# A change to a kernel

A Trainium2 kernel in raw Bass. Each change is traced through the code before it is run; then its result is given, and at the end why.

## The inputs

The reference program's inputs, by name, type and shape:

~~~text
x: float32 [3125, 128]
src: int32 [103125]
dst: int32 [103125]
edge_attr_16: float32 [103125, 16]
edge_weight: float32 [103125]
L0_gnn_W_enc: float32 [128, 128]
L0_gnn_b_enc: float32 [128]
L0_gnn_bn_gamma: float32 [128]
L0_gnn_bn_beta: float32 [128]
L0_gnn_bn_mean: float32 [128]
L0_gnn_bn_var: float32 [128]
L0_gnn_W1: float32 [128, 128]
L0_gnn_b1: float32 [128]
L0_gnn_W2: float32 [128, 128]
L0_gnn_b2: float32 [128]
L1_gnn_W_neigh: float32 [128, 128]
L1_gnn_W_self: float32 [128, 128]
L1_gnn_b_self: float32 [128]
L2_gnn_weights: float32 [5, 128, 128]
L2_gnn_biases: float32 [5, 128]
L2_gnn_edge_ws: float32 [5, 128, 16]
L2_gnn_edge_bs: float32 [5, 128]
L3_gnn_W: float32 [128, 128]
L3_gnn_edge_w: float32 [16, 128]
L3_gnn_b: float32 [128]
~~~

## The kernel

This version passes the check below. Parts that the changes do not touch are left out, as marked.

~~~python
from contextlib import ExitStack
import concourse.bass as bass
from concourse import mybir
import numpy as np
F32 = mybir.dt.float32
BF16 = mybir.dt.bfloat16
FP8 = mybir.dt.float8e4
I32 = mybir.dt.int32
ALU = mybir.AluOpType
ACT = mybir.ActivationFunctionType
AX = mybir.AxisListType
P = 128
N = 3125
NT = -(-N // P)
NP = NT * P
NLAST = N - (NT - 1) * P
E = 103125
EC = E // P
ET = EC + 1
ELAST = E - P * EC
EK = 16
EPS = 1e-5
SLOTS = 64
ROWS = E // SLOTS + 2
PAIRS = (NT + 1) // 2
COLS = PAIRS * P
CB = 8
CA_COUNT = 1
CA_WEIGHT = 2
CG = 16
CLAST = -(-NLAST // (2 * CG)) * 2 * CG
NGRP = ((PAIRS - 1) * P + CLAST) // CG
NBAT = NGRP * CG // CB
U = 8
NU = -(-ET // U)
ELU = E - (NU - 1) * U * P
WIN = 76
UB = 15
USTEP = 31
WOFF = 22
CH = 4
CHUNKS = [(c, min(CH, NT - c)) for c in range(0, NT, CH)]
GROUPS = [slice(a, b) for a, b in ((0, 1), (1, 3), (3, 7), (7, 13), (13, 19), (19, NT))]
NSG = len(GROUPS)
PK = EK + 2
GT = 5
NG = NT // GT
DUMP = NP
LN_STAGES = (2, 3, 8)
NONE, WEIGHT, ATTR, PROD = range(4)
def quick_constants():
    c = np.zeros((P, 4 * P), np.float32)
    c[:, 0:P] = np.eye(P)
    c[:, P:2 * P] = 1.0
    c[:, 2 * P:3 * P] = np.arange(P)[None, :]
    c[:, 3 * P:4 * P] = np.triu(np.ones((P, P)), 1)
    base = np.zeros((1, NU * U), np.float32)
    base[0] = np.repeat(USTEP * np.arange(NU) - WOFF, U)
    return {"c_quick": c, "c_base": base}
def dense_items():
    out = []
    for st, who in (("enc", "act"), ("gcn1", "act"), ("gcn2", "dve"), ("self", "dve")):
        out += [(st, c, w, who) for c, w in CHUNKS]
    out += [("neigh", 2 * q, min(2, NT - 2 * q), "dve") for q in range(PAIRS)]
    for l in range(5):
        out += [(f"edge{l}", c, w, "act" if l < 4 else "dve") for c, w in CHUNKS]
    out += [("last", c, w, "act") for c, w in CHUNKS]
    return out
def quick_program(nc, a, out, verdict, sems):
    with ExitStack() as ctx:
        def sb(name, shape, dt=F32):
            return ctx.enter_context(nc.sbuf_tensor("quick_" + name, shape, dt))
        def sem(name):
            return sems.enter_context(nc.semaphore("quick_" + name))
        const = sb("const", [P, 4 * P])
        ident, ones, iota, below = (const[:, i * P:(i + 1) * P] for i in range(4))
        A8 = sb("A8", [P, NT, NP], FP8)
        X = sb("X", [P, NT, P])
        T = sb("T", [P, NT, P])
        T3 = sb("T3", [P, NT, 3, P], BF16)
        PTc = sb("PTc", [P, 2, CH * P])
        W = sb("W", [P, 11, P])
        WEDGE = sb("WEDGE", [EK + 3, 5, P])
        big = sb("big", [P, 4 * NT * P])
        hot_low = sb("hot_low", [P, 2, CB * P], BF16)
        hot_high = sb("hot_high", [P, 2, 4, CB * NT], BF16)
        iota_b = sb("iota_b", [P, P], BF16)
        ident_b = sb("ident_b", [P, P], BF16)
        src_e = sb("src_e", [P, NU * U], I32)
        rel_e = sb("rel_e", [P, NU * U])
        dis_e = sb("dis_e", [P, NU * U])
        deg = sb("deg", [P, 10, NT])
        offs = sb("offs", [P, 8, NT])
        row_i = sb("row_i", [P, 3, NT], I32)
        stats = sb("stats", [P, NT, 6])
        mv = sb("mv", [P, NT, 2])
        sd = sb("sd", [P, 2, NT])
        flags = sb("flags", [P, 8 + NT])
        idx = sb("idx", [P, 3, U], I32)
        got = sb("got", [P, 3, U])
        zero_b = sb("zero_b", [1, 512], BF16)
        ones_b = sb("ones_b", [P, 1], BF16)
        root = sb("root", [P, 2, NT])
        DEG_IN, DEG_OUT1, DIS, DIS2, INV, DISSQ, DIS2SQ, SQ, SQ2, IN1 = range(10)
        work = A8[:, :, :].rearrange("p j n -> p (j n)")[:, 0:16 * NT * P].bitcast(F32)
        RAW = work[:, 0:2 * NT * P].bitcast(I32).rearrange("p (j s) -> p j s", j=NT)
        RAW_W = work[:, 0:2 * NT * P].rearrange("p (j s) -> p j s", j=NT)[:, :, 2 * SLOTS:4 * SLOTS]
        M1 = work[:, 2 * NT * P:3 * NT * P].rearrange("p (j s) -> p j s", j=NT)
        M2 = work[:, 3 * NT * P:4 * NT * P].rearrange("p (j s) -> p j s", j=NT)
        hist_hot = big[:, 0:3 * U * WIN // 2].bitcast(BF16).rearrange("p (b t w) -> p b t w", b=3, t=U)
        WRAW = big[:, 3800:4056].rearrange("p (b f) -> p b f", b=2)
        EWR = big[:, 4056:4136].rearrange("p (l k) -> p l k", l=5)
        rows = big[:, 4500:4500 + 4 * P].rearrange("p (r f) -> p r f", r=4)
        dst_p = big[:, 5050:5050 + ET].bitcast(I32)
        dst_n = big[:, 5860:5860 + ET].bitcast(I32)
        not_less = big[:, 6670:6670 + ET]
        count_row = big[0:1, 7500:7500 + NP]
        pos_i = big[0:NU, 1000:1000 + 2 * U * P].bitcast(I32).rearrange("p (a c) -> p a c", a=2)
        pos_f = T[0:NU, 0:2 * U, :].rearrange("p (a g) c -> p a (g c)", a=2)
        base = dis_e
        flat = T3[:, :, :, :].rearrange("p a b c -> p (a b c)")[:, 0:5 * 2 * PAIRS * SLOTS].rearrange(
            "p (k j s) -> p k j s", k=5, j=2 * PAIRS)
        wlists = T3[:, :, :, :].rearrange("p a b c -> p (a b c)")[:, 0:5 * COLS].rearrange("p (k m) -> p k m", k=5)
        t3_rest = T3[:, :, :, :].rearrange("p a b c -> p (a b c)")[:, 5 * COLS:]
        n_low = CA_WEIGHT * COLS // CB
        minus_low = t3_rest[:, 0:2 * n_low].bitcast(F32)
        squares = t3_rest[:, 2 * n_low:2 * n_low + CA_WEIGHT * P]
        lists = big[:, 0:5 * COLS // 2].bitcast(BF16).rearrange("p (k m) -> p k m", k=5)
        zero_i = big[0:3, 4200:4200 + 4 * SLOTS].bitcast(I32)
        bias = big[0:1, 11800:11800 + 4 * P].rearrange("p (r f) -> p r f", r=4)
        root_bn = big[:, 11284:11284 + 2 * P].rearrange("p (r f) -> p r f", r=2)
        bn = big[:, 10900:10900 + 3 * P].rearrange("p (r f) -> p r f", r=3)
        sq_row = big[0:1, 4500:4500 + NP]
        scratch = big[:, 7700:7700 + NP].bitcast(BF16).rearrange("p (b n) -> p b n", b=2)
        AW = big[:, :].rearrange("p (b j c) -> p b j c", b=4, j=NT)
        AUG = big[0:EK + 3, 0:NP]
        ea_u = big[:, NP:NP + 3 * P].rearrange("p (b t k) -> p b t k", b=3, t=U)
        eas = big[:, NP + 400:NP + 400 + 3 * 136].rearrange("p (b t k) -> p b t k", b=3, t=U)
        hot_d = big[:, NP + 900:NP + 900 + 3 * U * WIN].rearrange("p (b t w) -> p b t w", b=3, t=U)
        G = big[:, 2 * NP:2 * NP + 3 * U * P].rearrange("p (b t f) -> p b t f", b=3, t=U)
        EWB = big[:, 3 * NP:3 * NP + U * P].rearrange("p (t f) -> p t f", t=U)
        ea_t = big[:, 3 * NP + U * P:3 * NP + (U + 3) * P].rearrange("p (b c) -> p b c", b=3)
        b3_row = big[:, 3 * NP + 1500:3 * NP + 1500 + P]
        sum_t = T[:, :, :].rearrange("p j f -> p (j f)")
        ps = ctx.enter_context(nc.psum_tensor("quick_ps", [P, 8, 512], F32))
        psb = ps[:, :, :].rearrange("p b c -> p (b c)").bitcast(BF16).rearrange("p (b c) -> p b c", b=8)
        rows_d = nc.dram_tensor("quick_rows", [ROWS, 4 * SLOTS], I32).ap()
        dis_d = nc.dram_tensor("quick_dis", [NP, 1], F32).ap()
        roots_d = nc.dram_tensor("quick_roots", [3, NP], F32).ap()
        table_d = nc.dram_tensor("quick_table", [NP, P], F32).ap()
        wlist_d = nc.dram_tensor("quick_wlist", [P, 5, COLS], BF16).ap()
        loaded = sem("loaded")
        filled = sem("filled")
        pads_in = sem("pads_in")
        table_in = sem("table_in")
        pos_in = sem("pos_in")
        dst_in = sem("dst_in")
        pos_ready = sem("pos_ready")
        pos_turned = sem("pos_turned")
        turned_taken = sem("turned_taken")
        hist_ready = sem("hist_ready")
        hist_used = sem("hist_used")
        row_counted = sem("row_counted")
        ptr_ready = sem("ptr_ready")
        ptr_go = sem("ptr_go")
        w_turned = sem("w_turned")
        root_asked = sem("root_asked")
        root_done = sem("root_done")
        dve_done = sem("dve_done")
        rows_ready = sem("rows_ready")
        lists_in = sem("lists_in")
        flat_ready = sem("flat_ready")
        turn_ready = sem("turn_ready")
        turn_taken = sem("turn_taken")
        wl_out = sem("wl_out")
        wl_in = sem("wl_in")
        lows_ready = sem("lows_ready")
        squared = sem("squared")
        low_ready = sem("low_ready")
        high_ready = sem("high_ready")
        hot_ready = sem("hot_ready")
        hot_used = sem("hot_used")
        grp_free = sem("grp_free")
        adj_ready = sem("adj_ready")
# ... lines 185 to 190 left out
        dis_out = sem("dis_out")
        row_in = sem("row_in")
        p_ready = sem("p_ready")
        pt_ready = sem("pt_ready")
# ... lines 195 to 202 left out
        ea_taken = sem("ea_taken")
        dis_e_ready = sem("dis_e_ready")
        eas_ready = sem("eas_ready")
        unit_used = sem("unit_used")
# ... lines 207 to 226 left out
        ea_in = [sem(f"ea_in{r}") for r in range(3)]
        dis_got = [sem(f"dis_got{r}") for r in range(3)]
        rows_got = [sem(f"rows_got{r}") for r in range(3)]
        items = dense_items()
        NI = len(items)
# ... lines 232 to 236 left out
        def z_taken(k):
            who = items[k][3]
            return {"act": z_free_act, "dve": z_free_dve}[who], sum(i[3] == who for i in items[:k + 1])
        def before(k):
            return max((i for i in range(k) if place[i] % 2 == place[k] % 2), default=None)
        STAGES = list(first_item)
        SPLITS = ["gcn1", "gcn2", "edge0", "edge1", "edge2", "edge3", "edge4"]
        SOURCE = {"gcn1": "enc", "gcn2": "gcn1", "edge0": "neigh", "edge1": "edge0", "edge2": "edge1",
                  "edge3": "edge2", "edge4": "edge3"}
        def p_bank(k):
            return ps[:, place[k] % 2, :]
        def z_bank(k):
            return ps[:, 2 + place[k] % 2, :]
        def tiles_done_act(st):
            return sum(item_count[s] for s in STAGES[:STAGES.index(st) + 1] if items[first_item[s]][3] == "act")
        LOADED = [0]
        block = ctx.enter_context(nc.Block())
        @block.sync
        def _(sp):
            def load(dst, src, arrived=loaded):
                LOADED[0] += arrived is loaded
                return sp.dma_start(dst, src).then_inc(arrived, 16)
# ... lines 259 to 269 left out
            load(X[0:NLAST, NT - 1, :], a["x"][(NT - 1) * P:N, :])
            for i, n in enumerate(("L0_gnn_W_enc", "L0_gnn_W1", "L0_gnn_W2")):
                load(W[:, i, :], a[n])
            load(W[:, 4:9, :], a["L2_gnn_weights"].rearrange("l a b -> a l b"))
            load(W[:, 9, :], a["L3_gnn_W"])
            load(WRAW[:, 0, :], a["L1_gnn_W_neigh"])
            load(WRAW[:, 1, :], a["L1_gnn_W_self"])
            load(EWR[:, :, :], a["L2_gnn_edge_ws"].rearrange("l d e -> d l e"))
            load(WEDGE[EK:EK + 1, :, :], a["L2_gnn_edge_bs"].rearrange("(o l) d -> o l d", o=1))
            load(WEDGE[EK + 1:EK + 2, :, :], a["L2_gnn_biases"].rearrange("(o l) d -> o l d", o=1))
            load(WEDGE[EK + 2:EK + 3, :, :], a["L2_gnn_edge_bs"].rearrange("(o l) d -> o l d", o=1))
            for i, n in enumerate(("L0_gnn_b_enc", "L0_gnn_b1", "L0_gnn_b2", "L1_gnn_b_self")):
                load(bias[:, i, :], a[n].rearrange("(o d) -> o d", o=1))
            for i, n in enumerate(("L0_gnn_bn_gamma", "L0_gnn_bn_beta", "L0_gnn_bn_mean", "L0_gnn_bn_var")):
                load(rows[:, i, :], a[n].rearrange("(o d) -> o d", o=1).broadcast_to([P, P]))
            n_full = E // SLOTS
            rest = E - n_full * SLOTS
            src_d = a["src"]
            w_d = a["edge_weight"].bitcast(I32)
            load(rows_d[n_full - 1:ROWS, :], zero_i[:, :], pads_in)
            sp.wait_ge(pads_in, 16)
            for col, d in ((0, src_d), (2 * SLOTS, w_d)):
                load(rows_d[0:n_full, col:col + SLOTS], d[0:n_full * SLOTS].rearrange("(r s) -> r s", s=SLOTS), table_in)
                load(rows_d[0:n_full - 1, col + SLOTS:col + 2 * SLOTS],
                     d[SLOTS:n_full * SLOTS].rearrange("(r s) -> r s", s=SLOTS), table_in)
                tail = d[n_full * SLOTS:E].rearrange("(o s) -> o s", o=1)
                load(rows_d[n_full:n_full + 1, col:col + rest], tail, table_in)
                load(rows_d[n_full - 1:n_full, col + SLOTS:col + SLOTS + rest], tail, table_in)
            sp.wait_ge(sq_out, 1)
            sp.dma_start(roots_d[0:1, :].rearrange("o (j p) -> p (o j)", p=P), deg[:, SQ, :],
                         allow_slow_non_contiguous=True).then_inc(sq_in, 16)
            sp.wait_ge(sq_in, 16)
            sp.wait_ge(turn_taken, 10)
            sp.dma_start(sq_row, roots_d[0:1, :]).then_inc(sq_in, 16)
            sp.dma_start(wlist_d[:, :, :], lists[:, :, :]).then_inc(wl_out, 16)
            sp.wait_ge(dis_out, 1)
            sp.dma_start(dis_d.rearrange("(j p) o -> p (j o)", p=P), deg[:, DIS2, :],
                         allow_slow_non_contiguous=True).then_inc(row_in, 16)
            sp.dma_start(roots_d[1:2, :].rearrange("o (j p) -> p (o j)", p=P), deg[:, SQ2, :],
                         allow_slow_non_contiguous=True).then_inc(row_in, 16)
            sp.dma_start(roots_d[2:3, :].rearrange("o (j p) -> p (o j)", p=P), deg[:, DIS2, :],
                         allow_slow_non_contiguous=True).then_inc(row_in, 16)
            sp.wait_ge(p_ready, first_item["gcn2"] + item_count["gcn2"])
            sp.wait_ge(wl_out, 16)
            sp.dma_start(wlists[:, :, :], wlist_d[:, :, :]).then_inc(wl_in, 16)
            sp.wait_ge(p_ready, first_item["neigh"] + item_count["neigh"])
            sp.wait_ge(row_in, 48)
            sp.dma_start(AUG[EK + 1:EK + 3, :], roots_d[1:3, :]).then_inc(aug_rows, 16)
            sp.dma_start(b3_row, a["L3_gnn_b"].rearrange("(o d) -> o d", o=1).broadcast_to([P, P])).then_inc(aug_rows, 16)
            ea_d = a["edge_attr_16"]
            def unit(u, r, taken):
                sp.wait_ge(ea_taken, taken)
                sp.dma_start(ea_u[:, r, :, :], ea_d[bass.ds(u * (U * P), U * P), :].rearrange(
                    "(p t) k -> p t k", p=P)).then_inc(ea_in[r], 16)
            def all_units(base):
                with sp.Fori(0, NU // 3) as i:
                    for r in range(3):
                        unit(i * 3 + r, r, i * 3 + (r + 1 + base))
                unit(NU - 2, 0, NU - 2 + 1 + base)
                sp.wait_ge(ea_taken, NU + base)
                first, full = (NU - 1) * U * P, ELU // U
                sp.dma_start(ea_u[0:full, 1, :, :], ea_d[first:first + full * U, :].rearrange(
                    "(p t) k -> p t k", t=U)).then_inc(ea_in[1], 16)
                sp.dma_start(ea_u[full:full + 1, 1, 0:ELU - full * U, :], ea_d[first + full * U:E, :].rearrange(
                    "(p t) k -> p t k", p=1)).then_inc(ea_in[1], 16)
            all_units(0)
            sp.wait_ge(ewb_zero, 1)
            for t in range(U):
                sp.dma_start(EWB[t * EK:(t + 1) * EK, t, :], a["L3_gnn_edge_w"]).then_inc(ewb_zero, 16)
            for k in range(first_item["last"], NI):
                c, w = items[k][1:3]
                sp.wait_ge(*z_taken(k))
                sp.dma_start(table_d[c * P:(c + w) * P, :].rearrange("(j p) f -> p j f", p=P),
                             T[:, c:c + w, :]).then_inc(xw_out, 16)
# ... lines 344 to 349 left out
            sp.wait_ge(stored, 32)
        def wide(ap, n):
            return ap.unsqueeze(2).broadcast_to([ap.shape[0], ap.shape[1], n])
        def windows():
            step, over = USTEP * UB, WIN - USTEP
            copies, adds = [], []
            for b in range(-(-NU // UB)):
                lo = over if b else WOFF
                hi = min(step + over, NP - (step * b - WOFF))
                copies.append((b, lo, hi, step * b - WOFF + lo))
                if b:
                    adds.append((b, 0, over, step * b - WOFF))
            return copies, adds
        @block.gpsimd
        def _(pool):
            turns = [0]
            def fetch(k, r, u, out_of, table, arrived):
                pool.tensor_copy(idx[:, r, :], src_e[:, bass.ds(u * U, U)]).then_inc(pool_turn, 1)
                pool.wait_ge(pool_turn, k)
                gather(r, out_of, table, arrived)
            def gather(r, out_of, table, arrived):
                pool.sem_inc(scr, 1)
                for t in range(U):
                    pool.indirect_dma_start(out=out_of(r, t), out_offset=None, in_=table[:, :],
                                            in_offset=bass.IndirectOffsetOnAxis(ap=idx[:, r, t:t + 1], axis=0)
                                            ).then_inc(arrived[r], 16)
            pool.wait_ge(rows_ready, 1)
            pool.wait_ge(table_in, 8 * 16)
            for j in range(NT):
                pool.indirect_dma_start(out=RAW[:, j, :], out_offset=None, in_=rows_d[:, :],
                                        in_offset=bass.IndirectOffsetOnAxis(ap=row_i[:, 1, j:j + 1], axis=0)
                                        ).then_inc(lists_in, 16)
            pool.wait_ge(row_in, 48)
            pool.wait_ge(turned_taken, 1)
            def keep(r, u, n):
                pool.wait_ge(dis_got[r], n)
                pool.tensor_copy(dis_e[:, bass.ds(u * U, U)], got[:, r, :]).then_inc(dis_e_ready, 1)
            fetch(1, 0, 0, lambda r, t: got[:, r, t:t + 1], dis_d, dis_got)
            with pool.Fori(0, NU // 3) as i:
                for d in (1, 2, 3):
                    u = i * 3 + d
                    fetch(i * 3 + (d + 1), d % 3, u, lambda r, t: got[:, r, t:t + 1], dis_d, dis_got)
                    keep((d - 1) % 3, i * 3 + (d - 1), i * (16 * U) + 16 * U)
            fetch(NU, (NU - 1) % 3, NU - 1, lambda r, t: got[:, r, t:t + 1], dis_d, dis_got)
            keep((NU - 2) % 3, NU - 2, 16 * U * ((NU - 2) // 3 + 1))
            keep((NU - 1) % 3, NU - 1, 16 * U * ((NU - 1) // 3 + 1))
            pool.wait_ge(xw_out, 16 * item_count["last"])
            def rows_of(r, k):
                pool.wait_ge(gathered_used, k)
                pool.wait_ge(idx_ready, k)
                gather(r, lambda r, t: G[:, r, t, :], table_d, rows_got)
            with pool.Fori(0, NU // 3) as i:
                for r in range(3):
                    rows_of(r, i * 3 + (r + 1))
            rows_of(0, NU - 1)
            rows_of(1, NU)
        @block.vector
        def _(v):
            n = [0]
            def link(ins, wait=True):
                n[0] += 1
                ins.then_inc(dve_done, 1)
                if wait:
                    v.wait_ge(dve_done, n[0])
            tt, ts = v.tensor_tensor, v.tensor_scalar
            link(v.memset(dst_p[:, EC:ET], NP), False)
            link(v.memset(dst_n[:, EC:ET], NP), False)
            link(v.memset(pos_i[96:NU, 0, :], 0), False)
            link(v.memset(pos_i[96:NU, 1, :], -1000), False)
            link(v.memset(ones_b[:, :], 1.0), False)
            link(v.memset(zero_i[:, :], 0), False)
            link(v.memset(zero_b[:, :], 0.0), False)
            link(v.memset(deg[:, :, :], 1.0), False)
            link(v.memset(X[:, NT - 1, :], 0.0))
            v.sem_inc(filled, 1)
            v.sem_inc(ea_taken, 3)
            v.wait_ge(pos_in, 6 * 16)
            link(v.tensor_copy(pos_f[:, 1, :], pos_i[:, 1, :]))
            v.sem_inc(pos_ready, 1)
            link(v.tensor_copy(pos_f[:, 0, :], pos_i[:, 0, :]))
            v.sem_inc(pos_ready, 1)
            v.wait_ge(pos_turned, 1)
            def units_of(ap, half):
                return ap.rearrange("p (u t) -> p t u", t=U)[:, 4 * half:4 * half + 4, :]
            def turned(a_i, half):
                return ps[:, 4 + 2 * a_i + half, :].rearrange("p (t u) -> p t u", t=4)[:, :, 0:NU]
# ... lines 436 to 441 left out
            def window_of(to, u):
                return tt(to, iota[:, 0:WIN].unsqueeze(1).broadcast_to([P, U, WIN]),
                          wide(rel_e[:, bass.ds(u * U, U)], WIN), ALU.is_equal)
            def hist_unit(u, r, k):
                v.wait_ge(hist_used, k)
                window_of(hist_hot[:, r, :, :], u).then_inc(hist_ready, 1)
# ... lines 448 to 511 left out
            link(tt(T[:, :, :], T[:, :, :], bn[:, 2:3, :].broadcast_to([P, NT, P]), ALU.add))
            link(tt(T[:, :, :], T[:, :, :], wide(deg[:, DIS, :], P), ALU.mult))
            v.sem_inc(x_ready, 1)
            spread = iota.unsqueeze(1).broadcast_to([P, NT, P])
            link(tt(M1, spread, wide(offs[:, 4, :], P), ALU.is_ge), False)
            link(tt(M2, spread, wide(offs[:, 5, :], P), ALU.is_lt))
            link(tt(M1, M1, M2, ALU.mult))
            v.wait_ge(lists_in, NT * 16)
# ... lines 520 to 537 left out
            def low_hot(b, m, lists, n_c):
                return tt(hot_low[:, b, 0:n_c * P].rearrange("p (c l) -> p c l", c=n_c),
                          iota_b[:, :].unsqueeze(1).broadcast_to([P, n_c, P]),
                          wide(lists[:, 0, bass.ds(m, n_c)], P), ALU.is_equal)
            def high_hot(b, m, lists=lists):
                return tt(hot_high[:, b, 0, :].rearrange("p (c j) -> p c j", c=CB),
                          iota_b[:, 0:NT].unsqueeze(1).broadcast_to([P, CB, NT]),
                          wide(lists[:, 1, bass.ds(m, CB)], NT), ALU.is_equal)
            A8_words = A8[:, :, :].rearrange("p j n -> p (j n)").bitcast(I32).rearrange("p (j n) -> p j n", j=NT)
            link(v.memset(A8_words[:, :, ((NT - 1) * P + CLAST) // 4:], 0))
# ... lines 548 to 562 left out
            def split(st):
                base = SPLITS.index(st) * NSG
                def rest(g):
                    v.wait_ge(hi_ready, base + g + 1)
                    sl = GROUPS[g]
                    tt(T[:, sl, :], T[:, sl, :], T3[:, sl, 0, :], ALU.subtract).then_inc(r_ready, 1)
                def last(g):
                    v.wait_ge(mid_ready, base + g + 1)
                    sl = GROUPS[g]
                    tt(T3[:, sl, 2, :], T[:, sl, :], T3[:, sl, 1, :], ALU.subtract).then_inc(t3_ready, 1)
                for g in range(NSG):
                    rest(g)
                    if g:
                        last(g - 1)
                last(NSG - 1)
            def take(st, scale, tiles=None):
                for k in range(first_item[st], first_item[st] + item_count[st]):
                    if tiles is not None and k != tiles:
                        continue
                    c, w = items[k][1:3]
                    v.wait_ge(z_ready, k + 1)
                    for i in range(w):
                        ins = v.scalar_tensor_tensor(out=X[:, c + i, :], in0=z_bank(k)[:, i * P:(i + 1) * P],
                                                     scalar=deg[:, scale, c + i:c + i + 1], in1=X[:, c + i, :],
                                                     op0=ALU.mult, op1=ALU.add)
                    ins.then_inc(z_free_dve, 1)
                    v.wait_ge(*z_taken(k))
                    stats_of(c, w)
            def stats_of(c, w):
                for i in range(w):
                    ins = v.bn_stats(stats[:, c + i, :], X[:, c + i, :])
                link(ins)
                for i in range(w):
                    ins = v.bn_aggr(mv[:, c + i, :], stats[:, c + i, :])
                link(ins, False)
            roots = [2]
            def norm(out_t):
                v.wait_ge(dve_done, n[0])
                link(ts(root[:, 0, 0:NT], mv[:, :, 1], EPS, None, ALU.add))
                v.sem_inc(root_asked, 1)
                roots[0] += 1
                v.wait_ge(root_done, roots[0])
                link(v.reciprocal(sd[:, 0, :], root[:, 1, 0:NT]))
                for j in range(NT):
                    ins = ts(out_t[:, j, :], X[:, j, :], mv[:, j, 0:1], sd[:, 0, j:j + 1], ALU.subtract, ALU.mult)
                link(ins)
            link(v.reciprocal(deg[:, DIS2SQ, :], deg[:, DEG_OUT1, :]), False)
            v.wait_ge(root_done, 2)
            link(v.tensor_copy(deg[:, SQ2, :], root[:, 1, 0:NT]), False)
            link(v.reciprocal(deg[:, DIS2, :], root[:, 1, 0:NT]))
            v.sem_inc(dis_out, 1)
            split("gcn1")
            for j in range(NT):
                v.wait_ge(sums_in, j + 1)
                v.tensor_reduce(flags[:, 8 + j:9 + j], scratch[:, j % 2, 0:N], AX.X, ALU.max).then_inc(max_free, 1)
            v.wait_ge(max_free, NT)
            split("gcn2")
            take("gcn2", DIS)
            norm(T)
            v.sem_inc(x_ready, 1)
            for k in range(first_item["self"], first_item["self"] + item_count["self"]):
                c, w = items[k][1:3]
                v.wait_ge(z_ready, k + 1)
                tt(X[:, c:c + w, :], z_bank(k)[:, 0:w * P].rearrange("p (t f) -> p t f", t=w), T[:, c:c + w, :],
                   ALU.add).then_inc(z_free_dve, 1)
            v.wait_ge(wl_in, 16)
            done0 = NBAT
            for q in range(PAIRS):
                with v.Fori(0, (CLAST if q == PAIRS - 1 else P) // CB // 2) as i:
                    for b in range(2):
                        at = i * 2 + (b + q * (P // CB))
                        m = (i * 2 + b) * CB + q * P
                        v.wait_ge(hot_used, i * 2 + (b + q * (P // CB) + done0 + 1))
                        high_hot(b, m, wlists).then_inc(high_ready, 1)
                        low_hot(b, m, wlists, CB - CA_WEIGHT)
                        v.wait_ge(high_ready, i * 2 + (b + q * (P // CB) + 1))
                        tt(hot_high[:, b, 1:4, :].rearrange("p k (c j) -> p k c j", c=CB),
                           hot_high[:, b, 0:1, :].rearrange("p k (c j) -> p k c j", c=CB).broadcast_to([P, 3, CB, NT]),
                           wlists[:, 2:5, bass.ds(m, CB)].unsqueeze(3).broadcast_to([P, 3, CB, NT]),
                           ALU.mult).then_inc(hot_ready, 1)
                if q > 1:
                    take("neigh", INV, first_item["neigh"] + q - 2)
            for q in (PAIRS - 2, PAIRS - 1):
                take("neigh", INV, first_item["neigh"] + q)
            norm(X)
            link(tt(T[:, :, :], X[:, :, :], wide(deg[:, DIS2, :], P), ALU.mult))
            v.sem_inc(x_ready, 1)
            v.wait_ge(aug_rows, 32)
            link(v.memset(EWB[:, :, :], 0.0))
            v.sem_inc(ewb_zero, 1)
            def windows_of_unit(u, r):
                return window_of(hot_d[:, r, :, :], u)
            def attr_unit(u, r, k, got_n):
                v.wait_ge(ea_in[r], got_n)
                v.wait_ge(dis_e_ready, k)
                v.wait_ge(unit_used, k)
                tt(eas[:, r, :, 0:EK], ea_u[:, r, :, :], wide(dis_e[:, bass.ds(u * U, U)], EK), ALU.mult).then_inc(ea_taken, 1)
                v.tensor_copy(eas[:, r, :, EK], dis_e[:, bass.ds(u * U, U)])
                windows_of_unit(u, r).then_inc(eas_ready, 1)
            with v.Fori(0, NU // 3) as i:
# ... lines 663 to 674 left out
            for l in range(5):
                split(f"edge{l}")
            take("edge4", DIS2)
            norm(X)
            v.sem_inc(x_ready, 1)
# ... lines 680 to 689 left out
            v.sem_inc(msg_ready, 1)
            v.wait_ge(dis_e_ready, NU)
            for r in range(3):
                v.tensor_copy(idx[:, r, :], src_e[:, r * U:(r + 1) * U]).then_inc(idx_ready, 1)
            def product_unit(u, r, k, k2, got_n, more=True):
                v.wait_ge(gathered_used, k)
                windows_of_unit(u, r).then_inc(hotd_ready, 1)
                v.wait_ge(rows_got[r], got_n)
                if more:
                    v.tensor_copy(idx[:, r, :], src_e[:, bass.ds((u + 3) * U, U)]).then_inc(idx_ready, 1)
                for h in range(2):
                    v.wait_ge(e_ready, k2 + h)
                    sl = G[:, r, 4 * h:4 * h + 4, :]
                    tt(sl, sl, ps[:, 7, :].rearrange("p (t f) -> p t f", t=4), ALU.mult).then_inc(msg_ready, 1)
                    if h == 0:
                        v.sem_inc(ea_taken, 1)
# ... lines 706 to 725 left out
        def _(act):
            def root_of():
                roots[0] += 1
                act.wait_ge(root_asked, roots[0])
                if roots[0] == 1:
                    act.activation(root_bn[:, 1, :], root_bn[:, 0, :], ACT.Sqrt)
                act.activation(root[:, 1, :], root[:, 0, :], ACT.Sqrt).then_inc(root_done, 1)
            def move(k):
                act.wait_ge(p_ready, k + 1)
                if before(k) is not None:
                    act.wait_ge(z_ready, before(k) + 1)
                w = items[k][2] * P
                act.copy(PTc[:, place[k] % 2, 0:w], p_bank(k)[:, 0:w]).then_inc(pt_ready, 1)
# ... lines 739 to 751 left out
            def stage(st, extra=None):
                ks = range(first_item[st], first_item[st] + item_count[st])
                for k in ks:
                    move(k)
                    if items[k][3] == "act" and k > ks[0]:
                        take(k - 1)
                    if extra:
                        extra(k - ks[0])
                if items[ks[-1]][3] == "act":
                    take(ks[-1])
            def split(st):
                base = SPLITS.index(st) * NSG
                src_st = SOURCE[st]
                if src_st == "enc":
                    act.wait_ge(x_ready, 1)
                    act.wait_ge(turn_taken, 10)
                elif src_st == "neigh":
                    act.wait_ge(x_ready, 3)
                else:
                    act.wait_ge(*z_taken(first_item[src_st] + item_count[src_st] - 1))
                for g in range(NSG):
                    sl = GROUPS[g]
                    act.copy(T3[:, sl, 0, :], T[:, sl, :]).then_inc(hi_ready, 1)
                    if g:
                        mid(base, g - 1)
                mid(base, NSG - 1)
            def mid(base, g):
                sl = GROUPS[g]
                act.wait_ge(r_ready, base + g + 1)
                act.copy(T3[:, sl, 1, :], T[:, sl, :]).then_inc(mid_ready, 1)
# ... lines 782 to 791 left out
            def from_group(g, out_a, out_b, **narrow):
                for h, to in enumerate((out_a, out_b)):
                    if to is not None:
                        ins = act.activation(to, ps[:, 4 + 2 * g + h, 0:CG * NT].rearrange("p (c j) -> p j c", c=CG),
                                             ACT.Copy, **narrow)
                ins.then_inc(grp_free, 1)
            def minus_lows(lists, ca):
                theirs = lists[:, 0, :].rearrange("p (m c) -> p m c", c=CB)[:, :, CB - ca:CB]
                lows[0] += 1
                act.activation(minus_low[:, 0:ca * COLS // CB].rearrange("p (m c) -> p m c", c=ca), theirs, ACT.Copy,
                               scale=-1.0).then_inc(lows_ready, 1)
                act.wait_ge(lows_ready, lows[0])
            def low_hots(k, b, m, ca):
                act.wait_ge(hot_used, k + 1)
                act.wait_ge(low_ready, k + 1)
                for c in range(ca):
                    ins = act.activation(squares[:, c * P:(c + 1) * P], iota_b[:, :], ACT.Square,
                                         bias=minus_low[:, bass.ds(m * ca + c, 1)])
                ins.then_inc(squared, 1)
                act.wait_ge(squared, k + 1)
                act.activation(hot_low[:, b, (CB - ca) * P:], squares[:, 0:ca * P], ACT.Relu, bias=ones[:, 0:1],
                               scale=-1.0).then_inc(low_ready, 1)
# ... lines 814 to 821 left out
                second = None if q == PAIRS - 1 else A8[:, :, col + P:col + P + CG]
                for b in range(2 if m + 1 < NGRP else 0):
                    low_hots(2 * m + 2 + b, b, 2 * m + 2 + b, CA_COUNT)
                act.wait_ge(hot_used, 2 * m + 2 + 2)
                from_group(g, A8[:, :, col:col + CG], second, saturate=False)
            root_of()
            split("gcn1")
            def row_copies(i):
                for j in range(4 * i, min(4 * i + 4, NT)):
                    act.wait_ge(adj_ready, NT)
                    if j >= 2:
                        act.wait_ge(max_free, j - 1)
                    act.copy(scratch[:, j % 2, 0:N], A8[:, j, 0:N]).then_inc(sums_in, 1)
            stage("gcn1", row_copies)
            split("gcn2")
            stage("gcn2")
            root_of()
            stage("self")
            act.wait_ge(wl_in, 16)
            k0 = first_item["neigh"]
            act.wait_ge(z_ready, k0)
            def sums_out(q, par, w):
                act.wait_ge(p_ready, q + (k0 + 1))
                act.wait_ge(z_ready, q + (k0 - 1))
                act.copy(PTc[:, par, 0:w * P], p_bank(k0 + par)[:, 0:w * P]).then_inc(pt_ready, 1)
            def pair_out(q, par, follow, last=False):
                n_g = CLAST // CG if last else P // CG
                for g in range(n_g):
                    if follow and g == n_g - 1:
                        sums_out(q - 1, 1 - par, 2)
                    if not (last and g == n_g - 1):
                        for b in range(2):
                            m = q * (P // CB) + (2 * g + 2 + b)
                            low_hots(m + NBAT, b, m, CA_WEIGHT)
                    act.wait_ge(hot_used, q * (P // CB) + (2 * g + 2 + 2 + NBAT))
                    from_group(g % 2, AW[:, 2 * par, :, g * CG:(g + 1) * CG], AW[:, 2 * par + 1, :, g * CG:(g + 1) * CG])
            minus_lows(wlists, CA_WEIGHT)
            low_hots(NBAT, 0, 0, CA_WEIGHT)
            low_hots(NBAT + 1, 1, 1, CA_WEIGHT)
            pair_out(0, 0, False)
            with act.Fori(0, (PAIRS - 1) // 2 - 1) as i:
                pair_out(i * 2 + 1, 1, True)
                pair_out(i * 2 + 2, 0, True)
            pair_out(PAIRS - 2, 1, True)
            pair_out(PAIRS - 1, 0, True, last=True)
            sums_out(PAIRS - 1, 0, NT - 2 * (PAIRS - 1))
            root_of()
            for l in range(5):
                split(f"edge{l}")
                stage(f"edge{l}")
            root_of()
            stage("last")
            def turn_unit(r, k):
                act.wait_ge(et_ready, k)
                act.copy(ea_t[:, r, :], ps[:, 7, 0:P]).then_inc(et_in, 1)
            with act.Fori(0, NU // 3) as i:
                for r in range(3):
                    turn_unit(r, i * 3 + (r + 1))
            turn_unit(0, NU - 1)
            turn_unit(1, NU)
            root_of()
        @block.tensor
        def _(pe):
            mm = pe.matmul
            pe.sem_inc(hist_used, 3)
            pe.sem_inc(hot_used, 2)
            pe.sem_inc(unit_used, 3)
            pe.sem_inc(gathered_used, 3)
            def zero_bank(b):
                return mm(ps[:, b, :], zero_b[0:1, 0:P], zero_b[0:1, :], start=True, stop=False, skip_group_check=True)
            def by_bank(unit):
                for b in range(-(-NU // UB)):
                    m = min(UB, NU - b * UB)
                    with pe.Fori(0, m // 3) as i:
                        for r in range(3):
                            unit(b, i * (3 * USTEP) + r * USTEP, r, i * 3 + (b * UB + r), i)
                    for r in range(m % 3):
                        unit(b, (m // 3 * 3 + r) * USTEP, r, b * UB + m // 3 * 3 + r, None)
# ... lines 900 to 909 left out
            def hist_unit(b, col, r, u, _):
                pe.wait_ge(hist_ready, u + 1)
                for t in range(U):
                    ins = mm(ps[0:1, b, bass.ds(col, WIN)], ones_b[:, :], hist_hot[:, r, t, :],
                             start=False, stop=False, skip_group_check=True)
                ins.then_inc(hist_used, 1)
# ... lines 916 to 952 left out
            def buffers_free(k):
                if before(k) is not None:
                    pe.wait_ge(pt_ready, before(k) + 1)
            def turn(k, src):
                _, c, w, _ = items[k]
                buffers_free(k)
                for i in range(w):
                    ins = pe.transpose(p_bank(k)[:, i * P:(i + 1) * P], src[:, c + i, :], ident)
                ins.then_inc(p_ready, 1)
            def spread(k):
                st, c, w, _ = items[k]
                buffers_free(k)
                for j in range(NT):
                    if place[k] == 0:
                        for g, tiles in enumerate(GROUPS):
                            if tiles.start == j:
                                pe.wait_ge(t3_ready, SPLITS.index(st) * NSG + g + 1)
                    for part in range(3):
                        ins = mm(p_bank(k)[:, 0:w * P], T3[:, j, part, :], A8[:, j, c * P:(c + w) * P],
                                 start=(j == 0 and part == 0), stop=(j == NT - 1 and part == 2))
                ins.then_inc(p_ready, 1)
            def stage(st, fill):
                ks = range(first_item[st], first_item[st] + item_count[st])
                for k in ks:
                    fill(k)
                    if k > ks[0]:
                        product(k - 1)
                product(ks[-1])
            stage("enc", lambda k: turn(k, X))
            for m in range(10):
                k, half = m // 2, m % 2
# ... lines 984 to 1021 left out
            pe.wait_ge(x_ready, 2)
            stage("self", lambda k: turn(k, T))
            k0 = first_item["neigh"]
            def neigh(par, w, js):
                for j in js:
                    for i in range(w):
                        ins = mm(p_bank(k0 + par)[:, i * P:(i + 1) * P], T[:, j, :], AW[:, 2 * par + i, j, :],
                                 start=False, stop=False, skip_group_check=True)
                return ins
            def neigh_start(q, par, last=False):
                pe.wait_ge(grp_free, 2 * NGRP + 2 if last else q * (P // CG) + (NGRP + P // CG + 2))
                pe.wait_ge(pt_ready, q + (k0 - 1))
                zero_bank(par)
            def neigh_product(q, par, w):
                pe.wait_ge(pt_ready, q + (k0 + 1))
                pe.wait_ge(z_free_dve, q + (z_taken(k0 - 1)[1] - 1))
                for i in range(w):
                    ins = mm(z_bank(k0 + par)[:, i * P:(i + 1) * P], PTc[:, par, i * P:(i + 1) * P], W[:, 3, :],
                             start=True, stop=True)
                ins.then_inc(z_ready, 1)
# ... lines 1042 to 1071 left out
            def attr_unit(b, col, r, u, _):
                pe.wait_ge(eas_ready, u + 1)
                for t in range(U):
                    ins = mm(ps[0:EK + 1, b, bass.ds(col, WIN)], eas[:, r, t, :], hot_d[:, r, t, :],
                             start=False, stop=False, skip_group_check=True)
                ins.then_inc(unit_used, 1)
# ... lines 1078 to 1081 left out
            pe.wait_ge(x_ready, 4)
            stage("last", lambda k: turn(k, X))
            pe.wait_ge(flag_go, 1)
            mm(ps[0:1, 4, 0:1], sd[:, 1, 0:1], ones[:, 0:1], start=True, stop=True).then_inc(flag_mm, 1)
# ... lines 1086 to 1091 left out
            def product_unit(b, col, r, u, i):
# ... lines 1093 to 1106 left out
                for t in range(U):
                    if t == 4:
                        pe.wait_ge(msg_ready, u * 2 + 3)
                    ins = mm(ps[:, b, bass.ds(col, WIN)], G[:, r, t, :], hot_d[:, r, t, :],
                             start=False, stop=False, skip_group_check=True)
                ins.then_inc(gathered_used, 1)
# ... lines 1113 to 1118 left out
def steps():
    out = [("turn", "X", "PT"), ("dense", 0)]
    for st, kind, scale, loop in ((1, NONE, "dis", True), (2, NONE, "dis", True)):
        out += [("sum", kind, scale, loop), ("turn", "AG", "PT"), ("dense", st)]
    out += [("turn", "X", "XT"), ("sum", WEIGHT, "inv", False), ("turn", "AG", "PT")]
    out += [("sum", ATTR, "dis2", False), ("turn", "AG", "AUG"), ("dense", 3)]
    for st in range(4, 9):
        out += [("sum", NONE, "dis2", True), ("turn", "AG", "PT"), ("dense", st)]
    out += [("turn", "X", "PT"), ("dense", 9), ("sum", PROD, None, False), ("final",)]
    return out
# ... lines 1129 to 1141 left out
def general_program(nc, a, out, verdict, sems):
    with ExitStack() as ctx:
        def sb(name, shape, dt=F32):
            return ctx.enter_context(nc.sbuf_tensor(name, shape, dt))
        def sem(name):
            return sems.enter_context(nc.semaphore(name))
# ... lines 1148 to 1151 left out
        X = sb("X", [P, NT, P])
        T = sb("T", [P, NT, P])
        AG = sb("AG", [P, NT, P])
        Y = sb("Y", [P, NT, P])
        PT = sb("PT", [P, NP])
        XT = sb("XT", [P, NP])
        AUG = sb("AUG", [P, NP])
        W = sb("W", [P, 11, P])
        WRAW = sb("WRAW", [P, 2, P])
        EWR = sb("EWR", [P, 5, EK])
        WEDGE = sb("WEDGE", [EK + 1, 5, P])
# ... lines 1163 to 1173 left out
        deg = sb("deg", [P, 6, NT])
# ... lines 1175 to 1181 left out
        before = sb("before", [P, P])
# ... lines 1183 to 1195 left out
        z = ctx.enter_context(nc.psum_tensor("z", [P, 2, 2 * 512], F32))
        ps_hist = ctx.enter_context(nc.psum_tensor("ps_hist", [P, 512], F32))
        ps_row = ctx.enter_context(nc.psum_tensor("ps_row", [P, 512], F32))
        ps_mul = ctx.enter_context(nc.psum_tensor("ps_mul", [P, 512], F32))
        ps_sum = ctx.enter_context(nc.psum_tensor("ps_sum", [P, 512], F32))
        table = nc.dram_tensor("table", [NP, P], F32).ap()
        sums = nc.dram_tensor("sums", [NP + P, P], F32).ap()
# ... lines 1203 to 1244 left out
        def free_count(k):
            return sum(f == fills[k] for f in fills[:k + 1])
        z_free = {"act": z_free_act, "dve": z_free_dve}
        def tile(k, i):
            return z[:, k % 2, i * P:(i + 1) * P]
        def region(k):
            return z[:, k % 2, 0:GT * P]
# ... lines 1252 to 1261 left out
        N_LOADS = []
        def wanted(engine):
            return engine.value_load(verdict[0:1, 0:1], min_val=0, max_val=1)
        @block.sync
        def _(sp):
            with sp.If(wanted(sp) == 1):
                def load(dst, src, s=loaded):
                    sp.dma_start(dst, src).then_inc(s, 16)
                    if s is loaded:
                        N_LOADS.append(1)
# ... lines 1272 to 1297 left out
                for s in order:
                    if s[0] == "sum":
# ... lines 1300 to 1306 left out
                        if k:
                            sp.wait_ge(ag_ready, k)
                            sp.wait_ge(z_free_act, ag_turned[k - 1])
                        sp.dma_start(AG[:, :, :], sums[0:NP, :].rearrange("(j p) f -> p j f", p=P)).then_inc(summed, 16)
                        k += 1
                sp.wait_ge(x_ready, 4)
# ... lines 1313 to 1318 left out
        def _(pool):
            with pool.If(wanted(pool) == 1):
                pool.sem_inc(tile_through, 1)
                k = 0
                for s in order:
                    if s[0] != "sum":
                        continue
                    with pool.Fori(0, ET) as t:
# ... lines 1327 to 1329 left out
                        pool.indirect_dma_start(
                            out=gathered[:, :], out_offset=None, in_=table[:, :],
                            in_offset=bass.IndirectOffsetOnAxis(ap=src_col[:, 0:1], axis=0)).then_inc(gather_done[k], 16)
                        pool.wait_ge(joined_ready, t + (k * ET + 1))
                        pool.sem_inc(pool_turn, 1)
                        pool.wait_ge(zeroed, 16 * (k + 1))
                        pool.indirect_dma_start(
                            out=sums[:, :], out_offset=bass.IndirectOffsetOnAxis(ap=row_col[:, 0:1], axis=0),
                            in_=joined[:, :], in_offset=None, compute_op=ALU.add).then_inc(scatter_done[k], 16)
                        pool.wait_ge(scatter_done[k], t * 16 + 16)
# ... lines 1340 to 1342 left out
        TD = 12
        @block.vector
        def _(v):
            with v.If(wanted(v) == 1):
                n = [0]
                def link(ins, wait=True):
                    n[0] += 1
                    ins.then_inc(dve_done, 1)
                    if wait:
                        v.wait_ge(dve_done, n[0])
# ... lines 1353 to 1363 left out
                def histogram(which, slot, base):
# ... lines 1365 to 1368 left out
                    with v.Fori(0, ET // 2) as t2:
                        for b in range(2):
                            t = t2 * 2 + b
                            v.wait_ge(hot_used, t + (base + 1))
                            v.tensor_tensor(hot_low[:, b, :], iota_b[:, :],
                                            low[:, bass.ds(t, 1)].broadcast_to([P, P]), ALU.is_equal)
                            v.tensor_tensor(hot_high[:, b, 0:NT], iota_b[:, 0:NT],
                                            high[:, bass.ds(t, 1)].broadcast_to([P, NT]), ALU.is_equal).then_inc(hot_ready, 1)
                    v.wait_ge(hot_used, base + ET + 2)
                    link(v.tensor_copy(deg[:, slot, :], ps_hist[:, 0:NT]))
# ... lines 1379 to 1400 left out
                def scale_of(name):
                    return {"dis": 2, "dis2": 3, "inv": 4}[name]
                def each_node(kind):
                    return deg[:, scale_of(kind), :].unsqueeze(2).broadcast_to([P, NT, P])
                def norm(k0, out):
                    for g in range(NG):
                        v.wait_ge(z_ready, k0 + g + 1)
                        sl = slice(g * GT, (g + 1) * GT)
                        link(v.tensor_tensor(Y[:, sl, :], region(k0 + g).rearrange("p (t f) -> p t f", t=GT),
                                             X[:, sl, :], ALU.add))
                        v.sem_inc(z_free_dve, 1)
                    norm_rows(out)
# ... lines 1413 to 1434 left out
                for s in order:
# ... lines 1436 to 1456 left out
                    elif s[0] == "sum":
# ... lines 1458 to 1465 left out
                        with v.Fori(0, ET) as t:
                            def done(i):
                                v.wait_ge(dve_done, t * TD + (base + i))
                            v.wait_ge(tile_through, t + (first + 1))
                            v.tensor_copy(src_col[:, :], src_i[:, bass.ds(t, 1)]).then_inc(dve_done, 1)
                            v.tensor_copy(row_f[:, :], dst_f[:, bass.ds(t, 1)]).then_inc(dve_done, 1)
                            v.tensor_copy(pay_col[:, 0:EK], attr[:, bass.ds(t, 1), :].rearrange("p o k -> p (o k)")).then_inc(dve_done, 1)
                            v.tensor_copy(pay_col[:, EK:EK + 1], weight[:, bass.ds(t, 1)]).then_inc(dve_done, 1)
                            done(4)
                            v.tensor_scalar(diag[:, :], ident, row_f[:, 0:1], None, ALU.mult).then_inc(dve_done, 1)
# ... lines 1476 to 1622 left out
def build(nc, a, out):
    with ExitStack() as sems:
        verdict = sems.enter_context(nc.sbuf_tensor("verdict", [1, 1], I32))
        quick_program(nc, a, out, verdict, sems)
        general_program(nc, a, out, verdict, sems)
def host_arrays():
    c_general, c_sel = general_constants()
    return {"c_general": c_general, "c_sel": c_sel, **quick_constants()}
_OUT = "out_0_dram"
def kernel(**inputs):
    import concourse.bacc as bacc
    from concourse.bass_utils import run_bass_kernel_spmd
    nc = bacc.Bacc("TRN2", target_bir_lowering=False, num_devices=1)
    arrays, args = {}, {}
    for name, a in {**inputs, **host_arrays()}.items():
        a = np.ascontiguousarray(a)
        arrays[f"in_{name}_dram"] = a
        args[name] = nc.dram_tensor(f"in_{name}_dram", a.shape, mybir.dt.from_np(a.dtype), kind="ExternalInput").ap()
    out = nc.dram_tensor(_OUT, (N, P), F32, kind="ExternalOutput").ap()
    build(nc, args, out)
    return run_bass_kernel_spmd(nc, [arrays], core_ids=[0]).results[0][_OUT]
~~~

## The check

Each version is built for the chip and then run in the instruction-level simulator with its race detector on. The run must end, and the outputs must be finite and agree with the reference within bounds. A version can fail by a data race, a semaphore race, a deadlock, NaN or inf, wrong values, a read of memory that it has not written, or a refusal by the build. The simulator fills memory that was never written with NaN and refuses most reads of bytes that still belong to an earlier tile.

## Change 1, to the kernel above

~~~diff
--- before.py
+++ after.py
@@ -46,6 +46,7 @@
 GT = 5
 NG = NT // GT
 DUMP = NP
+DW = 16
 LN_STAGES = (2, 3, 8)
 NONE, WEIGHT, ATTR, PROD = range(4)
 def quick_constants():
@@ -97,7 +98,6 @@
         sd = sb("sd", [P, 2, NT])
         flags = sb("flags", [P, 8 + NT])
         idx = sb("idx", [P, 3, U], I32)
-        got = sb("got", [P, 3, U])
         zero_b = sb("zero_b", [1, 512], BF16)
         ones_b = sb("ones_b", [P, 1], BF16)
         root = sb("root", [P, 2, NT])
@@ -126,6 +126,8 @@
         minus_low = t3_rest[:, 0:2 * n_low].bitcast(F32)
         squares = t3_rest[:, 2 * n_low:2 * n_low + CA_WEIGHT * P]
         lists = big[:, 0:5 * COLS // 2].bitcast(BF16).rearrange("p (k m) -> p k m", k=5)
+        got = big[:, 0:3 * U * DW].rearrange("p (r t w) -> p r t w", r=3, t=U)
+        dis_w = big[:, 400:400 + NT * DW].rearrange("p (j w) -> p j w", j=NT)
         zero_i = big[0:3, 4200:4200 + 4 * SLOTS].bitcast(I32)
         bias = big[0:1, 11800:11800 + 4 * P].rearrange("p (r f) -> p r f", r=4)
         root_bn = big[:, 11284:11284 + 2 * P].rearrange("p (r f) -> p r f", r=2)
@@ -145,7 +147,7 @@
         ps = ctx.enter_context(nc.psum_tensor("quick_ps", [P, 8, 512], F32))
         psb = ps[:, :, :].rearrange("p b c -> p (b c)").bitcast(BF16).rearrange("p (b c) -> p b c", b=8)
         rows_d = nc.dram_tensor("quick_rows", [ROWS, 4 * SLOTS], I32).ap()
-        dis_d = nc.dram_tensor("quick_dis", [NP, 1], F32).ap()
+        dis_d = nc.dram_tensor("quick_dis", [NP, DW], F32).ap()
         roots_d = nc.dram_tensor("quick_roots", [3, NP], F32).ap()
         table_d = nc.dram_tensor("quick_table", [NP, P], F32).ap()
         wlist_d = nc.dram_tensor("quick_wlist", [P, 5, COLS], BF16).ap()
@@ -303,8 +305,7 @@
             sp.dma_start(sq_row, roots_d[0:1, :]).then_inc(sq_in, 16)
             sp.dma_start(wlist_d[:, :, :], lists[:, :, :]).then_inc(wl_out, 16)
             sp.wait_ge(dis_out, 1)
-            sp.dma_start(dis_d.rearrange("(j p) o -> p (j o)", p=P), deg[:, DIS2, :],
-                         allow_slow_non_contiguous=True).then_inc(row_in, 16)
+            sp.dma_start(dis_d.rearrange("(j p) o -> p j o", p=P), dis_w[:, :, :]).then_inc(row_in, 16)
             sp.dma_start(roots_d[1:2, :].rearrange("o (j p) -> p (o j)", p=P), deg[:, SQ2, :],
                          allow_slow_non_contiguous=True).then_inc(row_in, 16)
             sp.dma_start(roots_d[2:3, :].rearrange("o (j p) -> p (o j)", p=P), deg[:, DIS2, :],
@@ -383,14 +384,14 @@
             pool.wait_ge(turned_taken, 1)
             def keep(r, u, n):
                 pool.wait_ge(dis_got[r], n)
-                pool.tensor_copy(dis_e[:, bass.ds(u * U, U)], got[:, r, :]).then_inc(dis_e_ready, 1)
-            fetch(1, 0, 0, lambda r, t: got[:, r, t:t + 1], dis_d, dis_got)
+                pool.tensor_copy(dis_e[:, bass.ds(u * U, U)], got[:, r, :, 0]).then_inc(dis_e_ready, 1)
+            fetch(1, 0, 0, lambda r, t: got[:, r, t, :], dis_d, dis_got)
             with pool.Fori(0, NU // 3) as i:
                 for d in (1, 2, 3):
                     u = i * 3 + d
-                    fetch(i * 3 + (d + 1), d % 3, u, lambda r, t: got[:, r, t:t + 1], dis_d, dis_got)
+                    fetch(i * 3 + (d + 1), d % 3, u, lambda r, t: got[:, r, t, :], dis_d, dis_got)
                     keep((d - 1) % 3, i * 3 + (d - 1), i * (16 * U) + 16 * U)
-            fetch(NU, (NU - 1) % 3, NU - 1, lambda r, t: got[:, r, t:t + 1], dis_d, dis_got)
+            fetch(NU, (NU - 1) % 3, NU - 1, lambda r, t: got[:, r, t, :], dis_d, dis_got)
             keep((NU - 2) % 3, NU - 2, 16 * U * ((NU - 2) // 3 + 1))
             keep((NU - 1) % 3, NU - 1, 16 * U * ((NU - 1) // 3 + 1))
             pool.wait_ge(xw_out, 16 * item_count["last"])
@@ -610,6 +611,7 @@
             v.wait_ge(root_done, 2)
             link(v.tensor_copy(deg[:, SQ2, :], root[:, 1, 0:NT]), False)
             link(v.reciprocal(deg[:, DIS2, :], root[:, 1, 0:NT]))
+            link(v.tensor_copy(dis_w[:, :, :], wide(deg[:, DIS2, :], DW)))
             v.sem_inc(dis_out, 1)
             split("gcn1")
             for j in range(NT):
@@ -855,6 +857,7 @@
                             low_hots(m + NBAT, b, m, CA_WEIGHT)
                     act.wait_ge(hot_used, q * (P // CB) + (2 * g + 2 + 2 + NBAT))
                     from_group(g % 2, AW[:, 2 * par, :, g * CG:(g + 1) * CG], AW[:, 2 * par + 1, :, g * CG:(g + 1) * CG])
+            act.wait_ge(dis_e_ready, NU)
             minus_lows(wlists, CA_WEIGHT)
             low_hots(NBAT, 0, 0, CA_WEIGHT)
             low_hots(NBAT + 1, 1, 1, CA_WEIGHT)
~~~

### Trace

1. The hunks, in order.
 - `DW = 16` is a new width.
 - The separate SBUF buffer `got` `[P, 3, U]` is removed.
 - `got = big[:, 0:3 * U * DW]` is `big` columns 0 to 383; `dis_w = big[:, 400:400 + NT * DW]` is columns 400 to 799.
 - `dis_d` grows from `[NP, 1]` to `[NP, DW]` in DRAM.
 - The SP store into `dis_d` now reads `dis_w` instead of `deg[:, DIS2, :]`, still adding 16 to `row_in`.
 - The Pool fetches write `got[:, r, t, :]`, 16 words; `keep` reads `got[:, r, :, 0]`.
 - DVE gains `link(v.tensor_copy(dis_w[:, :, :], wide(deg[:, DIS2, :], DW)))` before `v.sem_inc(dis_out, 1)`.
 - ACT gains `act.wait_ge(dis_e_ready, NU)` before `minus_lows(wlists, CA_WEIGHT)`.

2. Constants. NT = 25, NP = 3200. E = 103125 gives EC = 805, ET = 806, NU = 101. PAIRS = 13, COLS = 1664. `big` has 4 * 25 * 128 = 12800 words per partition.

3. Shapes of the new operands. `dis_w` is [128, 25, 16], and `wide(deg[:, DIS2, :], 16)` is [128, 25, 16] with a step of 0 in the last dim, fp32 in SBUF on DVE. The store's target, `dis_d.rearrange("(j p) o -> p j o", p=P)`, is [128, 25, 16] with contiguous runs of 16 words, so dropping `allow_slow_non_contiguous` leaves a contiguous last dim. Each gather moves a row of 64 bytes into [128, 16]. `got[:, r, :, 0]` is [128, 8] with a step of 16 words, matching `dis_e[:, bass.ds(u * U, U)]`. All of these are well formed. All 16 words of a row hold the same value, so column 0 carries the old value.

4. Is `dis_w` written before it is read? The reciprocal into `deg[:, DIS2, :]` is linked with its wait, the copy is linked with its wait, and only then comes `v.sem_inc(dis_out, 1)`. SP has `sp.wait_ge(dis_out, 1)` before the store. Pool has `pool.wait_ge(row_in, 48)`, the full sum of three DMAs, before the first fetch. That chain is complete.

5. Reuse of the three `got` slots. First trip, i = 0: fetch of unit 0 into slot 0 precedes the loop; d = 1 fetches unit 1 into slot 1 and keeps unit 0 at `dis_got[0]` >= 128; d = 2 fetches unit 2 and keeps unit 1; d = 3 fetches unit 3 into slot 0, after unit 0 was kept. The `keep` copy comes before the `idx` copy of the next fetch, and two fetch waits on `pool_turn` separate it from the slot's refill. Each core can run ahead on its own partitions, but the copies work on the same partitions in and out, and `pool_turn` counts a later instruction that every core finishes after its share of the earlier one. A middle trip, i = 16, keeps units 48, 49 and 50 at 16 * 128 + 128 = 2176. After i = 32 units 0 to 99 have been fetched; the last fetch is unit 100 into slot 1, and the two last keeps raise `dis_e_ready` to 101. Slots and counts close.

6. The late side of `big`: does ACT overwrite `got` while gathers run? The first `from_group` into `AW`, which starts at `big` column 0, comes in `pair_out(0, 0, False)`, after `act.wait_ge(dis_e_ready, NU)`. At 101 every gather and every keep is finished, and the `dis_w` store ended at `row_in` 48. Could this wait hang? Pool's needs before 101 are `rows_ready`, `table_in`, `row_in`, `turned_taken` and its own counts; the printed fetch lines wait on nothing that ACT does after this point. ACT's second `root_of()` and the earlier stages precede the new wait. The late side holds.

7. The early side: who owns `big` columns 0 to 799 before the new writes? `hist_hot` covers 0 to 911, an early histogram buffer. Then `lists = big[:, 0:5 * COLS // 2]` covers 5 * 1664 / 2 = 4160 words, columns 0 to 4159. Both `got` and `dis_w` lie wholly inside `lists`.

8. Readers of `lists`. DVE reads it in `high_hot` and in `low_hot` while it builds A8; these are before the copy into `dis_w` on the same engine. ACT's second `root_of()` comes after `act.wait_ge(hot_used, 2 * m + 2 + 2)`, so `v.wait_ge(root_done, 2)` comes after PE has consumed the hots. ACT's `minus_lows` reads `lists` only for negated copies, which finish before the low hots under `lows_ready`. The compute readers are ordered before DVE's copy.

9. One more reader remains, a DMA: `sp.dma_start(wlist_d[:, :, :], lists[:, :, :]).then_inc(wl_out, 16)`. SP issues it after `sp.wait_ge(turn_taken, 10)`, and the next line is `sp.wait_ge(dis_out, 1)`. It reads columns 0 to 4159, hence every byte of `dis_w` and `got`. Who waits for `wl_out`? The printed waiter is `sp.wait_ge(wl_out, 16)`, and it stands after `sp.wait_ge(p_ready, first_item["gcn2"] + item_count["gcn2"])`, long after the new writes have been issued.

10. Does another chain cover it? DVE's way to the copy is `root_done` 2, from ACT, fed by `hot_used` and the A8 work. None of those printed semaphores is incremented by the `wlist_d` store. `sq_in` reaches 32 through the `sq_row` load, a different DMA, issued before it; its completion says nothing about the later store. `wl_in` does follow `wl_out`, and protects `AW` by `act.wait_ge(wl_in, 16)`, but DVE's `v.wait_ge(wl_in, 16)` comes much later, before the neigh loop. In the version before the change the printed writers between the store and that wait used `scratch` at 7700 to 10899, outside `lists`, so no earlier wait was needed.

11. Does SP's issue order help? SP may issue the `wlist_d` store first, but the DVE copy is not on that queue. The Trainium skill's DMA page (DMA: Bandwidth & Descriptors) says that issuing engines do not order DMA completion and that the completion semaphore is the order a kernel author has. So the DMA's read of columns 400 to 799 and DVE's write of the same columns are unordered. The same holds for the gathers into columns 0 to 383: Pool waits for `row_in` 48, which is counted by other DMAs than the `wlist_d` store.

12. The omitted DVE lines (548 to 562, within the A8 build) and `group` are left out and could hold another wait; no printed line shows one, and the diff adds none.

13. In time the store would probably have ended well before A8 is built, so the values would likely be right. The race check, however, concerns ordering, not likelihood: the pair has no wait between its two accesses on any schedule.

14. Weighing. Shapes, slot counts, the late `AW` side and the wait of 101 hold. The one fault found is the pair `wlist_d` store reading `lists` against DVE writing `dis_w`, met first at the new `tensor_copy`, with the Pool gathers into `got` as a second instance. The forecast is a data race, reported before any output is compared; the remaining doubt lies in the unseen lines.

Verdict before the run: it fails with a data race (chance of passing: 13 in 100).

### Result

The version failed with a data race.

~~~text
RaceCondition: Single-core race (core 0)
WRITE(quick_big) without proper synchronization with prior op READ(quick_big) that updates quick_wl_out to 16, but this WRITE only waited on quick_wl_out >= 0. The prior op is SDMA packets on HWDGE queue of SP (qSPDynamicHW) engines 0,1,2,3,4,5,6,7,8,9,10,11,12,13,14,15 (#42 on engine 0).
Prior Instruction I-99 :  SP DMACopy out=[dt.bfloat16@quick_wlist_set:[[8320, 128], [1, 8320]]] in=[dt.bfloat16@quick_big_set:[[25600, 128], [1, 8320]]] queue=qSPDynamicHW mode=Copy oob_is_err=True cce_op=AluOpType.bypass single_packet=False ant_dge_precooked=True  update:S[quick_wl_out]+=16
Current Instruction I-952 : DVE TensorCopy wait:S[quick_dve_done]>=98 out=[dt.float32@quick_big_set+400:[[12800, 128], [1, 400]]] in=[dt.float32@quick_deg_set+75:[[250, 128], [1, 25], [0, 16]]]  update:S[quick_dve_done]++1
~~~

## Trying a fix

Steps 9 to 11 found this fault: I-99 is the `wlist_d` store reading `lists`, I-952 the `dis_w` copy at columns 400 to 799, with `quick_wl_out` waited on at 0. DVE must wait for 16 there; `row_in` then orders Pool's `got` gathers too.

~~~diff
--- before.py
+++ after.py
@@ -612,4 +612,5 @@
             link(v.tensor_copy(deg[:, SQ2, :], root[:, 1, 0:NT]), False)
             link(v.reciprocal(deg[:, DIS2, :], root[:, 1, 0:NT]))
+            v.wait_ge(wl_out, 16)
             link(v.tensor_copy(dis_w[:, :, :], wide(deg[:, DIS2, :], DW)))
             v.sem_inc(dis_out, 1)
~~~

One store adds 16 to `wl_out`, so DVE's copy follows its whole read. `dis_out`, the `dis_d` store and `row_in` 48 carry that order to Pool. A deadlock would need the store's `turn_taken` or `sq_in` wait to depend on DVE work after this point; the A8 build already uses `lists`, so that is unlikely. A fault hidden behind the first, in left-out accesses to `big` or the `got` slots, is the remaining risk; a pass is expected. Chance of passing: 88 in 100.

The patched version passed the check.

The run confirms the wait and shows no second fault; the patched version was not run on a chip. It cures the fault. The wait holds DVE for the whole store, though its copy writes only columns 400 to 799; with `dis_w` in free columns outside `lists` the copy would not need it, which was not run. The words "`row_in` then orders" credit the patch with an order that was there before it: `row_in` already ordered the gathers after the store's read. That nothing left out makes a cycle was a guess, borne out.

## Why change 1 failed

A new writer on another engine must be ordered after the DMA's read: by the DMA's full completion count, here 16, or by that of later DMAs whose packets follow on the same rings, since the Trainium skill's DMA page says that when a later descriptor completes, an earlier one in its queue has finished reading. DVE's copy had neither. Before the change the printed lines first overwrote the reused columns after `wl_in`, and `deg` and a separate `got` held these values. On a chip the missing order is real and could corrupt `wlist_d`; whether timing ever exposes it is not run.

The trace in hindsight. The forecast was right; steps 9 and 10 decided it. Step 11 is false where it says of the gathers "The same holds": they follow `row_in` 48, counted by later SP stores on the same queue, and within one ring a later packet's write comes after an earlier packet's read. The `wlist_d` store and the `row_in` stores all have 128 outermost, so each uses the same 16 engines. Step 14 repeats the slip where it calls the gathers a second instance. Step 12's doubt about lines 548 to 562 is settled by the message's wait of 0. Step 13's timing was a guess.

To carry over. When a buffer is moved into a shared region, list every access to that region, DMA reads included, and check that each new writer is ordered after them, directly or through a chain of semaphores; for a DMA's read, its own completion count or that of later DMAs on the same rings gives that order. A wait that comes only after the new write does not count.
